# A change to a kernel

A Trainium2 kernel in raw Bass. Each change is traced through the code before it is run; then its result is given, and at the end why.

## The inputs

From the reference program:

~~~python
kernel_name = 'mk_adj_resnorm_d2_adj_r2_100cc3'
~~~

The reference program's inputs, by name, type and shape:

~~~text
x: float32 [8, 1024, 64]
adj: float32 [1024, 1024]
L0_gnn_weight: float32 [320, 64]
L0_gnn_bias: float32 [64]
L1_gnn_Wh: float32 [8, 64, 128]
L1_gnn_bh: float32 [8, 128]
L1_gnn_W_out: float32 [1024, 64]
L1_gnn_b_out: float32 [64]
~~~

## The kernel

This version passes the check below. Parts that the changes do not touch are left out, as marked.

~~~python
from contextlib import ExitStack
import concourse.bass as bass
from concourse import mybir
P = 128
ALU = mybir.AluOpType
ACT = mybir.ActivationFunctionType
F32 = mybir.dt.float32
F32R = mybir.dt.float32r
I32 = mybir.dt.int32
AX_X = mybir.AxisListType.X
NEG_INF = -1e16
NEVER = 1e30
LOWEST = -3e38
SLOPE = 0.01
EPS = 1e-5
BANK = 512
class Job:
    def __init__(self, pair, odd, shift=0):
        n = odd + shift
        self.pair = pair + n // 2
        self.odd = n % 2
        self.at = (pair, odd)
    def back(self, n):
        return Job(self.at[0], self.at[1], -n)
    def count(self, each, plus=0):
        return self.pair * (2 * each) + (self.odd * each + plus)
def wait(eng, sem, value):
    if isinstance(value, int) and value <= 0:
        return
    eng.wait_ge(sem, value)
def program(nc, x, adj, w0, b0, wh, bh, wout, bout, out):
    B, N, C = x.shape
    H, _, D = wh.shape
    NT = N // P
    HT = NT // 2
    JOBS1 = B * H
    JOBS = JOBS1 + B
    assert 2 * C == P and D == P and N == 2 * BANK and H % 2 == 0 and B % 2 == 0
    with ExitStack() as ctx:
        def sb(name, shape, dt=F32, to=ctx):
            return to.enter_context(nc.sbuf_tensor(name, shape, dt))
        def sem(name):
            return ctx.enter_context(nc.semaphore(name))
        x1_dram = nc.dram_tensor("x1_scratch", [B, P, NT * C], F32, kind="Internal").ap()
# ... lines 45 to 57 left out
def prologue(nc, ctx, sem, env):
    x, adj, w0, b0, wh, bh, bout = (env[k] for k in ("x", "adj", "w0", "b0", "wh", "bh", "bout"))
    B, N, C, H, NT = (env[k] for k in ("B", "N", "C", "H", "NT"))
# ... lines 61 to 63 left out
    BC = B * C
    NP = B // 2
    assert B == NT and B == H
    with ExitStack() as tmp:
        def sb(name, shape, dt=F32):
            return tmp.enter_context(nc.sbuf_tensor(name, shape, dt))
        bank = tmp.enter_context(nc.psum_tensor("pro_psum", [P, 8, BANK], F32))
# ... lines 71 to 83 left out
        stat = sb("stat", [P, 2, 4, B])
# ... lines 85 to 119 left out
        s_x1 = sem("p_x1")
# ... lines 121 to 134 left out
        def adj_banks(t):
            return bank[:, 2 * (t % 2):2 * (t % 2) + 2, :].rearrange("p a (j n) -> p (a j) n", n=P)
        def x1_banks(t):
            return bank[:, 4 + 2 * (t % 2):6 + 2 * (t % 2), :].rearrange("p a (b n) -> p (a b) n", n=P)
        def u_banks(t):
            return bank[:, 4 * (t % 2):4 * (t % 2) + 4, 0:4 * C].rearrange("p b (k n) -> p b k n", k=2)
        m_bank = bank[:, 6, :].rearrange("p (h k c) -> p h k c", k=2, c=C)
        @block.sync
        def _(sp):
            for t in range(NT):
                sp.dma_start(graph[:, t, :], adj[t * P:(t + 1) * P, :]).then_inc(s_adj[t], 16)
            for t in range(NT):
                sp.wait_ge(s_x1, t + 1)
                sp.dma_start(x1_dram.rearrange("b p (t c) -> p t b c", c=C)[:, t], x1[:, t % 2, :, 0]
                             ).then_inc(s_st[t % 2], 16)
            sp.wait_ge(s_mlo, 1)
            sp.dma_start(m_now[:].bitcast(F32), m_table[:, 0].bitcast(F32).rearrange("p k c -> p (k c)")
                         ).then_inc(s_mfirst, 16)
            for k in range(2):
                sp.wait_ge(s_st[k], 16 * (NT // 2))
            sp.wait_ge(s_mfirst, 16)
        @block.scalar
        def _(act):
            for k in range(2):
                act.dma_start(wk[k * C:(k + 1) * C], w0.rearrange("(k c) o -> c k o", c=C)).then_inc(s_wk, 16)
            for b in range(B):
                act.dma_start(x0[:, :, b * C:(b + 1) * C],
                              x[b].rearrange("(t p) c -> p t c", p=P)).then_inc(s_x[b // 2], 16)
            act.dma_start(bias0[:], b0.rearrange("(a c) -> a c", a=1).broadcast_to([P, C])).then_inc(s_w, 16)
            act.dma_start(out_bias[:], bout.rearrange("(a c) -> a c", a=1).broadcast_to([P, C])).then_inc(s_w, 16)
            act.dma_start(w_rows, wh.rearrange("h c d -> c h d")).then_inc(s_w, 16)
            act.dma_start(bias_rows[:], bh).then_inc(s_w, 16)
# ... lines 167 to 188 left out
            def high_part(t):
                act.wait_ge(s_t1, t + 1)
                nc.scalar.activation(x_hi[:, :, t * P:(t + 1) * P], x1_banks(t), ACT.Copy).then_inc(s_hi, 1)
# ... lines 192 to 198 left out
        @block.gpsimd
        def _(pool):
            nc.gpsimd.memset(ident[:], 0.0)
            nc.gpsimd.memset(wbd[:], 0.0)
            nc.gpsimd.memset(sel[:], 0.0)
            nc.gpsimd.memset(half[:], -0.5).then_inc(s_blank, 1)
            pool.wait_ge(s_blank, 1)
            nc.gpsimd.affine_select(out=ident[:], in_=ident[:], compare_op=ALU.not_equal, fill=1.0, base=0,
                                    pattern=[[-1, P]], channel_multiplier=1).then_inc(s_id, 1)
            pool.wait_ge(s_w, 64)
            for t in range(NT):
                pool.wait_ge(s_ud, t + 1)
                nc.gpsimd.tensor_tensor(x0[:, t].rearrange("p (b c) -> p b c", b=B),
                                        x0[:, t].rearrange("p (b c) -> p b c", b=B),
                                        bias0[:].rearrange("p (a c) -> p a c", a=1).broadcast_to([P, B, C]),
                                        ALU.add).then_inc(s_own, 1)
            for t in range(NT):
                pool.wait_ge(s_sum, t + 1)
                nc.gpsimd.tensor_scalar(stat[:, t % 2, 1], stat[:, t % 2, 0], -1.0 / C, 0.0,
                                        ALU.mult, ALU.add).then_inc(s_lp, 1)
                pool.wait_ge(s_ssq, t + 1)
                nc.gpsimd.tensor_scalar(stat[:, t % 2, 3], stat[:, t % 2, 2], 1.0 / C, EPS,
                                        ALU.mult, ALU.add).then_inc(s_lp, 1)
                pool.wait_ge(s_lp, 3 * t + 2)
                nc.gpsimd.tensor_tensor(stat[:, t % 2, 3], stat[:, t % 2, 3], half[:], ALU.pow).then_inc(s_lp, 1)
        @block.vector
        def _(dve):
            dve.wait_ge(s_id, 1)
            nc.vector.tensor_tensor(dup[:], ident[:, 0:C], ident[:, C:P], ALU.add).then_inc(s_setup, 1)
            dve.wait_ge(s_setup, 1)
            for k in range(2):
# ... lines 230 to 235 left out
            for k, part in enumerate(diagonal):
                nc.vector.tensor_tensor(wbd[part, 2, k, :], wk[part, 1, :], wk[part, 3, :], ALU.add).then_inc(s_wbd, 1)
                nc.vector.tensor_tensor(wbd[part, 1, k, :], wk[part, 2, :], wk[part, 4, :], ALU.add).then_inc(s_wbd, 1)
            dve.wait_ge(s_wbd, 4)
            for k, part in enumerate(diagonal):
# ... lines 241 to 243 left out
            for k, part in enumerate(diagonal):
                nc.vector.tensor_tensor(wbd[part, 1, k, :], wbd[part, 1, k, :], wbd[part, 1, k, :],
                                        ALU.add).then_inc(s_wbd, 1)
            for t in range(NT):
                dve.wait_ge(s_ahi, t + 1)
# ... lines 249 to 257 left out
            for t in range(NT):
                nc.vector.tensor_reduce(lows[:, t:t + 1], graph[:, t, :], AX_X, ALU.min).then_inc(s_bad, 1)
                dve.wait_ge(s_vhi, t + 1)
                nc.vector.tensor_tensor(v_lo[:, t], bank[:, t % 2, :], v_hi[:, t].bitcast(F32),
                                        ALU.subtract).then_inc(s_vlo, 1)
            for t in range(NT):
                nc.vector.tensor_tensor(diag_tiles[:, t, :], graph[:, t, t * P:(t + 1) * P], ident[:],
                                        ALU.mult).then_inc(s_bad, 1)
            dve.wait_ge(s_bad, 2 * NT)
            nc.vector.reduce_sum(diag[:], diag_tiles, AX_X).then_inc(s_bad, 1)
            nc.vector.tensor_reduce(bad[:, 0:1], lows[:], AX_X, ALU.min).then_inc(s_bad, 1)
            dve.wait_ge(s_bad, 2 * NT + 2)
            nc.vector.tensor_reduce(bad[:, 1:2], diag[:], AX_X, ALU.min).then_inc(s_bad, 1)
            nc.vector.tensor_scalar(bad[:, 2:3], bad[:, 0:1], 0.0, None, ALU.is_lt).then_inc(s_bad, 1)
            dve.wait_ge(s_bad, 2 * NT + 4)
            nc.vector.scalar_tensor_tensor(out=bad[:, 3:4], in0=bad[:, 1:2], scalar=0.0, in1=bad[:, 2:3],
                                           op0=ALU.is_le, op1=ALU.max).then_inc(s_bad, 1)
            def residual(t):
                dve.wait_ge(s_av, NT + t + 1)
                if t == 0:
                    dve.wait_ge(s_own, NT)
                nc.vector.tensor_tensor(resid[:, t % 2].rearrange("p b c -> p (b c)"), bank[:, t % 2, :], x0[:, t],
                                        ALU.add).then_inc(s_r, 1)
                dve.wait_ge(s_r, t + 1)
                nc.vector.reduce_sum(stat[:, t % 2, 0], resid[:, t % 2], AX_X).then_inc(s_sum, 1)
            def low_part(t):
                dve.wait_ge(s_hi, t + 1)
                nc.vector.tensor_tensor(x_lo[:, :, t * P:(t + 1) * P], x1_banks(t),
                                        x_hi[:, :, t * P:(t + 1) * P].bitcast(F32), ALU.subtract).then_inc(s_lo, 1)
            residual(0)
            for t in range(NT):
                k = t % 2
                dve.wait_ge(s_lp, 3 * t + 1)
                if t >= 1:
                    dve.wait_ge(s_x1, t)
                nc.vector.tensor_tensor(cen[:, k], resid[:, k],
                                        stat[:, k, 1].rearrange("p (b c) -> p b c", c=1).broadcast_to([P, B, C]),
                                        ALU.add).then_inc(s_cen, 1)
                if t >= 2:
                    low_part(t - 2)
                if t == 0:
# ... lines 299 to 301 left out
                    dve.wait_ge(s_badt, 1)
                    nc.vector.tensor_reduce(badrow[:], bank[0:1, 2, 0:P], AX_X, ALU.max).then_inc(s_bad, 1)
                    dve.wait_ge(s_bad, 2 * NT + 6)
                    nc.vector.tensor_copy(general[0:1, :], badrow[:]).then_inc(s_bad, 1)
                dve.wait_ge(s_sq, t + 1)
                nc.vector.reduce_sum(stat[:, k, 2], sq[:, k], AX_X).then_inc(s_ssq, 1)
                if t + 1 < NT:
                    residual(t + 1)
# ... lines 310 to 315 left out
                nc.vector.tensor_tensor(x1[:, k], cen[:, k].rearrange("p b (k c) -> p b k c", k=1).broadcast_to([P, B, 2, C]),
                                        stat[:, k, 3].rearrange("p (b k c) -> p b k c", c=1, k=1).broadcast_to([P, B, 2, C]),
                                        ALU.mult).then_inc(s_x1, 1)
            low_part(NT - 1)
        @block.tensor
        def _(pe):
# ... lines 322 to 371 left out
            def turn_x1(t):
                pe.wait_ge(s_x1, t + 1)
                if t >= 2:
                    pe.wait_ge(s_lo, t - 1)
                for b in range(B):
                    last = nc.tensor.transpose(x1_banks(t)[:, b, :], x1[:, t % 2, b].rearrange("p k c -> p (k c)"),
                                               ident[:])
                last.then_inc(s_t1, 1)
# ... lines 380 to 395 left out
def attention(nc, ctx, sem, env):
    wh, wout, out = (env[k] for k in ("wh", "wout", "out"))
    B, N, C, H, D, NT, HT, JOBS1, JOBS = (env[k] for k in ("B", "N", "C", "H", "D", "NT", "HT", "JOBS1", "JOBS"))
# ... lines 399 to 401 left out
    def sb(name, shape, dt=F32):
        return ctx.enter_context(nc.sbuf_tensor(name, shape, dt))
    def ps(name, shape):
        return ctx.enter_context(nc.psum_tensor(name, shape, F32))
# ... lines 406 to 427 left out
    recip = sb("recip", [P, 2, NT])
    fin, fin2 = (head_neg[:, k].rearrange("p (t c) -> p t c", c=C) for k in range(2))
    x1_b, y_out = (head_act[:, k].rearrange("p (t c) -> p t c", c=C) for k in range(2))
    h_now = m_table[:].rearrange("p h k c -> p (h k c)").bitcast(F32)
    stat = sb("fstat", [P, 4, NT])
    idle = sb("idle", [P, NT])
    consts = sb("consts", [P, 5, NT])
    s_scores = sem("scores_ready")
    s_gated = sem("gated_ready")
    s_shift = sem("shift_ready")
    s_exp = sem("exp_ready")
    s_prob = sem("prob_ready")
    s_turned = sem("turned_ready")
    s_prob_t = sem("prob_t_ready")
    s_mixed = sem("mixed_ready")
    s_recip = sem("recip_ready")
    s_rst = sem("recip_stored")
    s_rbc = [sem(f"recip_spread{a}") for a in range(2)]
    s_norm = sem("mixed_n_ready")
    s_post = sem("post_product_ready")
    s_raw = sem("head_split_ready")
    s_act = sem("head_act_ready")
    s_out1 = sem("wout_product_ready")
    s_acc = sem("h_acc_ready")
    s_zero = sem("h_acc_zeroed")
    s_y = sem("y_product_ready")
    s_yraw = sem("y_raw_ready")
    s_yhi = sem("y_high_ready")
    s_ylow = sem("y_low_ready")
    s_ylo = [sem(f"y_low_moved{k}") for k in range(2)]
    s_h = sem("h_product_ready")
    s_hhi = sem("h_high_ready")
    s_hlo = sem("h_low_ready")
    s_hsp = sem("h_parts_spread")
    s_hrow = sem("h_rows_product_ready")
    s_hrc = sem("h_rows_ready")
    s_fin = sem("fin_ready")
    s_fd = sem("final_steps_dve")
    s_fs = sem("final_sums")
    s_fp = sem("final_steps_pool")
    s_m = sem("m_loaded")
    s_xr = [sem(f"x_rows_loaded{k}") for k in range(2)]
    s_wl = [sem(f"w_loaded{k}") for k in range(2)]
    s_x1 = sem("x1_b_loaded")
    s_store = sem("out_stored")
    s_consts = sem("consts_ready")
    s_gen = sem("general_dve")
    def kind(n):
        return 0 if n < 0 or n >= JOBS else 1 if n < JOBS1 else 2
    def run(eng, body):
        def one(n):
            body(Job(n // 2, n % 2), kind(n + 1), kind(n), kind(n - 1), kind(n - 2))
        for n in range(2):
            one(n)
        with eng.Fori(1, JOBS1 // 2 - 1) as pair:
            for odd in range(2):
                body(Job(pair, odd), 1, 1, 1, 1)
        for n in range(JOBS1 - 2, JOBS1 + 2):
            one(n)
        with eng.Fori(JOBS1 // 2 + 1, JOBS // 2 - 1) as pair:
            for odd in range(2):
                body(Job(pair, odd), 2, 2, 2, 2)
        for n in range(JOBS - 2, JOBS + 2):
            one(n)
    def pair_ahead(job):
        return job.odd == 0 and not (isinstance(job.pair, int) and job.pair >= JOBS1 // 2 - 1)
    def own_rows(job):
        return slice(job.odd * C, (job.odd + 1) * C)
    def batch(job, k):
        return job.pair // (H // 2) if k == 1 else (job.pair - JOBS1 // 2) * 2 + job.odd
    def head(job):
        return (job.pair % (H // 2)) * 2 + job.odd
    recip_dram = nc.dram_tensor("recip_scratch", [2, N], F32, kind="Internal").ap()
    block = ctx.enter_context(nc.Block())
    @block.sync
    def _(sp):
        def load_m(pair):
            sp.wait_ge(s_y, pair * 2)
            sp.dma_start(m_now[:].bitcast(F32),
                         m_table[:, pair % (H // 2)].bitcast(F32).rearrange("p k c -> p (k c)")).then_inc(s_m, 16)
        def move_low(job):
            sp.wait_ge(s_ylow, job.count(2, 2))
            other = slice((1 - job.odd) * C, (2 - job.odd) * C)
            sp.dma_start(y_parts[other, job.odd].bitcast(F32), y_raw[own_rows(job), :]).then_inc(s_ylo[job.odd], 16)
        def load_rows(job):
            wait(sp, s_mixed, job.count(2, -2))
            sp.dma_start(x_rows[:, job.odd], x1_dram[batch(job, 1)]).then_inc(s_xr[job.odd], 16)
        def load_weights(job):
            wait(sp, s_out1, job.count(1, -1))
            sp.dma_start(bias_now[:, job.odd], head_bias[:, head(job)]).then_inc(s_wl[job.odd], 16)
            for k in range(2):
                sp.dma_start(w_now[k * C:(k + 1) * C, job.odd], wh[head(job)]).then_inc(s_wl[job.odd], 16)
            sp.dma_start(wout_now[:, job.odd], wout.rearrange("(h d) c -> h d c", h=H)[head(job)]
                         ).then_inc(s_wl[job.odd], 16)
        def spread_recip(job, a):
            row = recip_dram[job.odd, a * BANK:(a + 1) * BANK]
            sp.wait_ge(s_recip, job.count(2, a + 1))
            with nc.allow_non_contiguous_dma(reason="512 numbers"):
                sp.dma_start(row.rearrange("(t p) -> p t", p=P), recip[:, job.odd, a * HT:(a + 1) * HT]
                             ).then_inc(s_rst, 16)
            sp.wait_ge(s_rst, job.count(32, 16 * a + 16))
            sp.dma_start(recip_b[:, a], row.rearrange("(k n) -> k n", k=1).broadcast_to([P, BANK])
                         ).then_inc(s_rbc[a], 16)
        def body(job, nxt, now, bef, bef2):
            if now == 1 and pair_ahead(job):
                load_m(job.pair + 1)
            if now == 1:
                load_rows(job)
            if bef:
                spread_recip(job.back(1), 1)
            if nxt == 1:
                move_low(job.back(-1))
            if now == 1:
                load_weights(job)
            if now:
                spread_recip(job, 0)
            if bef2 == 2:
                j2 = job.back(2)
                b = batch(j2, 2)
                sp.wait_ge(s_fd, j2.count(5, 5 - 5 * JOBS1))
                sp.dma_start(out[b].rearrange("(t p) c -> p t c", p=P), y_out).then_inc(s_store, 16)
            if bef == 2:
                j1 = job.back(1)
                if isinstance(j1.pair, int) and j1.pair == JOBS1 // 2 and j1.odd == 0:
                    sp.wait_ge(s_out1, JOBS1)
                wait(sp, s_fd, j1.count(5, 0 - 5 * JOBS1))
                sp.dma_start(x1_b.rearrange("p t c -> p (t c)"), x1_dram[batch(j1, 2)]).then_inc(s_x1, 16)
        move_low(Job(0, 0))
        run(sp, body)
        sp.wait_ge(s_store, 16 * B)
    @block.tensor
    def _(pe):
        def y_product(pair, a):
            cols = slice(a * BANK, (a + 1) * BANK)
            b = pair // (H // 2)
            nc.tensor.matmul(small[:], m_now[:], x_hi[:, b, cols], start=True, stop=False)
            nc.tensor.matmul(small[:], m_now[:], x_lo[:, b, cols], start=False, stop=True).then_inc(s_y, 1)
        def h_product(job, a):
            b = batch(job, 2)
            pe.wait_ge(s_acc, b * H + H)
            nc.tensor.matmul(small[:], sel[:, a], h_acc[:, b], start=True, stop=True).then_inc(s_h, 1)
        def post_product(job, k, a):
            pe.wait_ge(s_norm, job.count(2, a + 1))
            if k == 1:
                pe.wait_ge(s_wl[job.odd], job.pair * 64 + 64)
                nc.tensor.matmul(small[:], w_now[:, job.odd], mixed_n[:], start=True,
                                 stop=True).then_inc(s_post, 1)
            else:
                for i in range(HT):
                    last = nc.tensor.matmul(small[:, i * C:(i + 1) * C], mixed_n[:, i * P:(i + 1) * P],
                                            dup[:], start=True, stop=True)
                last.then_inc(s_post, 1)
        def post_free(job, k, a):
            if k == 1:
                wait(pe, s_raw, job.count(2, a + 1))
            elif k == 2:
                pe.wait_ge(s_fin, job.count(2, a + 1 - 2 * JOBS1))
        def body(job, nxt, now, bef, bef2):
            j1, j2, jn = job.back(1), job.back(2), job.back(-1)
            def mix(t):
                a, pair = t // HT, t % HT
                if pair == 0:
                    pe.wait_ge(s_prob_t, j1.count(NT, a * HT + HT))
                    wait(pe, s_norm, j1.count(2, a))
                if t == 0:
                    if bef == 1:
                        pe.wait_ge(s_xr[j1.odd], j1.pair * 16 + 16)
                    else:
                        pe.wait_ge(s_hrc, j1.count(1, 1 - JOBS1))
                for e in range(2):
                    m = 2 * pair + e
                    last = nc.tensor.matmul(mixed[e * C:(e + 1) * C, :], x_rows[:, j1.odd, m * C:(m + 1) * C],
                                            prob_t[:, a, m, :], start=(pair == 0), stop=(pair == HT - 1))
                if pair == HT - 1:
                    last.then_inc(s_mixed, 1)
            for t in range(NT):
                if bef and t % HT == HT - 1:
                    mix(t)
                if now:
                    wait(pe, s_gated, job.count(NT, t - 1))
                    if t == 0 and now == 1:
                        pe.wait_ge(s_yhi, job.count(1, 1))
# ... lines 610 to 622 left out
                if (t >= 3 and now) or (t < 3 and bef):
                    pe.wait_ge(s_prob, job.count(NT, t - 2))
                    wait(pe, s_prob_t, job.count(NT, t - 3))
                    for m in range(NT):
                        last = nc.tensor.transpose(turned[:, m, :], prob[:, (t - 3) % 4, m * P:(m + 1) * P], ident[:])
                    last.then_inc(s_turned, 1)
                if t == 1 and bef2:
                    post_free(j2, bef2, 0)
                    post_product(j2, bef2, 1)
                if t == 3 and bef2 == 1:
                    pe.wait_ge(s_act, j2.count(2, 2))
                    for a in range(2):
                        last = nc.tensor.matmul(small[a * C:(a + 1) * C, :], wout_now[:, j2.odd], head_act[:, a],
                                                start=True, stop=True)
                    last.then_inc(s_out1, 1)
                if t == 3 and now == 2:
                    if bef2 == 1:
                        pe.wait_ge(s_acc, j2.count(1, 1))
                    else:
                        post_free(j2, bef2, 1)
                    for i in range(HT):
                        last = nc.tensor.transpose(small[:, i * P:(i + 1) * P], h_now[:, i * P:(i + 1) * P], ident[:])
                    last.then_inc(s_hrow, 1)
                if t == (4 if nxt == 2 else 5) and bef2 == 1:
                    pe.wait_ge(s_acc, j2.count(1, 1))
                if t in (5, 6) and now == 1 and pair_ahead(job):
                    if t == 5:
                        pe.wait_ge(s_m, job.pair * 16 + 16)
                    else:
                        pe.wait_ge(s_yraw, job.pair * 2 + 3)
                    y_product(job.pair + 1, t - 5)
                if t in (4, 5) and nxt == 2:
                    if t == 4 and now == 2:
                        pe.wait_ge(s_hrc, job.count(1, 1 - JOBS1))
                    wait(pe, s_hhi, jn.count(2, t - 4 - 2 * JOBS1))
                    h_product(jn, t - 4)
                if t == 7 and bef:
                    if now == 1 and pair_ahead(job):
                        pe.wait_ge(s_yraw, job.pair * 2 + 4)
                    elif nxt == 2:
                        pe.wait_ge(s_hhi, jn.count(2, 2 - 2 * JOBS1))
                    elif nxt == 0:
                        post_free(j2, bef2, 1)
                        if now == 2:
                            pe.wait_ge(s_hrc, job.count(1, 1 - JOBS1))
                    post_product(j1, bef, 0)
                if bef and t % HT == 0:
                    mix(t)
# ... lines 671 to 675 left out
    def _(act):
        def y_copy(pair, a):
            act.wait_ge(s_y, pair * 2 + (a + 1))
            nc.scalar.activation(y_raw[:, a * BANK:(a + 1) * BANK], small[:], ACT.Copy).then_inc(s_yraw, 1)
        def y_high(job):
            rows = own_rows(job)
            act.wait_ge(s_yraw, job.pair * 2 + 2)
            nc.scalar.activation(y_parts[rows, job.odd], y_raw[rows, :], ACT.Copy).then_inc(s_yhi, 1)
        def h_high(job, a):
            cols = slice(a * BANK, (a + 1) * BANK)
            act.wait_ge(s_h, job.count(2, a + 1 - 2 * JOBS1))
            wait(act, s_hrow, job.count(1, -JOBS1))
            rows = slice(a * C, (a + 1) * C)
            nc.scalar.activation(h_now[rows, :], small[rows, :], ACT.Copy)
            nc.scalar.activation(y_parts[:, job.odd, cols], small[:], ACT.Copy)
            if isinstance(job.pair, int) and job.pair == JOBS1 // 2 and job.odd == 0:
                act.wait_ge(s_ylo[1], JOBS1 // 2 * 16)
            wait(act, s_hlo, job.count(2, a - 1 - 2 * JOBS1))
            nc.scalar.activation(y_raw[:, cols], small[:], ACT.Copy).then_inc(s_hhi, 1)
        def head_out(job, a):
            act.wait_ge(s_post, job.count(2, a + 1))
            wait(act, s_out1, job.count(1, 0))
            nc.scalar.activation(head_act[:, a], small[:], ACT.Relu, bias=bias_now[:, job.odd, 0:1], scale=1.0)
            nc.scalar.activation(head_neg[:, a], small[:], ACT.Relu, bias=bias_now[:, job.odd, 1:2],
                                 scale=-SLOPE).then_inc(s_raw, 1)
        def body(job, nxt, now, bef, bef2):
            j1, j2, jn = job.back(1), job.back(2), job.back(-1)
            for t in range(NT):
                if (t >= 1 and now) or (t < 1 and bef):
                    act.wait_ge(s_shift, job.count(NT, t))
                    wait(act, s_turned, job.count(NT, t - 4))
                    k = (t - 1) % NT
                    nc.scalar.activation(prob[:, k % 4], gated[:, k % 2], ACT.Exp, bias=neg_max[:, k:k + 1],
                                         scale=1.0).then_inc(s_exp, 1)
                if (t >= 3 and now) or (t < 3 and bef):
                    k = (t - 3) % NT
                    act.wait_ge(s_turned, job.count(NT, t - 2))
                    if k % HT == 0:
                        wait(act, s_mixed, (job if t >= 3 else j1).count(2, k // HT - 1))
                    nc.scalar.activation(prob_t[:, k // HT, :, (k % HT) * P:(k % HT + 1) * P], turned[:],
                                         ACT.Copy).then_inc(s_prob_t, 1)
                if t == 1 and bef2 == 1:
                    head_out(j2, 1)
                if t == 3 and now == 2:
                    act.wait_ge(s_hrow, job.count(1, 1 - JOBS1))
                    act.wait_ge(s_mixed, job.count(2, -2))
                    nc.scalar.activation(x_rows[:, job.odd].rearrange("p (a i c) -> p i a c", a=2, c=C),
                                         small[:].rearrange("p (i a c) -> p i a c", a=2, c=C),
                                         ACT.Copy).then_inc(s_hrc, 1)
                if t == 1 and nxt == 1:
                    y_high(jn)
                if t in (5, 6) and now == 1 and pair_ahead(job):
                    if t == 5:
                        act.wait_ge(s_ylo[1], job.pair * 16 + 16)
                    y_copy(job.pair + 1, t - 5)
                if t in (4, 5) and nxt == 2:
                    h_high(jn, t - 4)
                if t == 7 and bef == 1:
                    head_out(j1, 0)
        for a in range(2):
            y_copy(0, a)
        y_high(Job(0, 0))
        run(act, body)
    @block.gpsimd
    def _(pool):
        nc.gpsimd.memset(h_acc[:], 0.0).then_inc(s_zero, 1)
        for k, value in enumerate((-1.0, -0.5, -1.0 / C, 1.0 / C, EPS)):
            nc.gpsimd.memset(consts[:, k], value).then_inc(s_consts, 1)
        pool.wait_ge(s_consts, 5)
        def y_low(job, a, shifts):
            rows, cols = own_rows(job), slice(a * BANK, (a + 1) * BANK)
            pool.wait_ge(s_yhi, job.count(1, 1))
            wait(pool, s_shift, shifts)
            nc.gpsimd.tensor_tensor(y_raw[rows, cols], y_raw[rows, cols], y_parts[rows, job.odd, cols].bitcast(F32),
                                    ALU.subtract).then_inc(s_ylow, 1)
            pool.wait_ge(s_ylow, job.count(2, a + 1))
        def h_low(job, a, shifts):
            cols = slice(a * BANK, (a + 1) * BANK)
            pool.wait_ge(s_hsp, job.count(4, 2 * a + 2 - 4 * JOBS1))
            pool.wait_ge(s_shift, shifts)
            nc.gpsimd.tensor_tensor(y_parts[C:P, job.odd, cols], y_raw[C:P, cols],
                                    y_parts[C:P, job.odd, cols].bitcast(F32), ALU.subtract).then_inc(s_hlo, 1)
            pool.wait_ge(s_hlo, job.count(2, a + 1 - 2 * JOBS1))
        def leaky(job, a):
            pool.wait_ge(s_raw, job.count(2, a + 1))
            nc.gpsimd.tensor_tensor(head_act[:, a], head_act[:, a], head_neg[:, a], ALU.subtract).then_inc(s_act, 1)
        def body(job, nxt, now, bef, bef2):
            j1, j2, jn = job.back(1), job.back(2), job.back(-1)
            for t in range(NT):
                if now:
                    pool.wait_ge(s_gated, job.count(NT, t + 1))
                    nc.gpsimd.tensor_tensor(neg_max[:, t:t + 1], row_max[:, t:t + 1], consts[:, 0, 0:1], ALU.mult)
                    nc.gpsimd.tensor_scalar(mask_at[:, t:t + 1], row_max[:, t:t + 1], 0.0, NEVER, ALU.is_le,
                                            ALU.mult).then_inc(s_shift, 1)
                if t in (2, 3) and nxt == 1:
                    y_low(jn, t - 2, job.count(NT, t + 1))
                if t == 2 and bef2 == 1:
                    leaky(j2, 1)
                if t in (4, 5) and nxt == 2:
                    h_low(jn, t - 4, job.count(NT, t + 1))
                if t == 7 and bef == 1:
                    leaky(j1, 0)
                if bef2 == 2 and t == 3:
                    pool.wait_ge(s_fs, j2.count(2, 1 - 2 * JOBS1))
                    nc.gpsimd.tensor_tensor(stat[:, 1], stat[:, 0], consts[:, 2], ALU.mult).then_inc(s_fp, 1)
                if bef2 == 2 and t == 4:
                    pool.wait_ge(s_fs, j2.count(2, 2 - 2 * JOBS1))
                    nc.gpsimd.tensor_tensor(stat[:, 3], stat[:, 2], consts[:, 3], ALU.mult).then_inc(s_fp, 1)
                    pool.wait_ge(s_fp, j2.count(4, 2 - 4 * JOBS1))
                    nc.gpsimd.tensor_tensor(stat[:, 3], stat[:, 3], consts[:, 4], ALU.add).then_inc(s_fp, 1)
                    pool.wait_ge(s_fp, j2.count(4, 3 - 4 * JOBS1))
                    nc.gpsimd.tensor_tensor(stat[:, 3], stat[:, 3], consts[:, 1], ALU.pow).then_inc(s_fp, 1)
        for a in range(2):
            y_low(Job(0, 0), a, 0)
        run(pool, body)
    @block.vector
    def _(dve):
        def h_parts(job, a):
            cols = slice(a * BANK, (a + 1) * BANK)
            dve.wait_ge(s_hhi, job.count(2, a + 1 - 2 * JOBS1))
            nc.vector.tensor_scalar(x_hi[:, batch(job, 2), cols], y_parts[:, job.odd, cols].bitcast(F32), 1.0, None,
                                    ALU.mult).then_inc(s_hsp, 1)
            nc.vector.tensor_tensor(x_lo[:, batch(job, 2), cols], y_raw[:, cols],
                                    y_parts[:, job.odd, cols].bitcast(F32), ALU.subtract).then_inc(s_hsp, 1)
        def reciprocals(job, a):
            dve.wait_ge(s_prob, job.count(NT, a * HT + HT))
            cols = slice(a * HT, (a + 1) * HT)
            nc.vector.reciprocal(recip[:, job.odd, cols], row_sum[:, job.odd, cols]).then_inc(s_recip, 1)
        def normalise(job, a):
            dve.wait_ge(s_mixed, job.count(2, a + 1))
            dve.wait_ge(s_rbc[a], job.count(16, 16))
            wait(dve, s_post, job.count(2, a))
            nc.vector.tensor_tensor(mixed_n[:], mixed[:], recip_b[:, a], ALU.mult).then_inc(s_norm, 1)
        def accumulate(job):
            dve.wait_ge(s_out1, job.count(1, 1))
            wait(dve, s_acc, job.count(1, 0))
            b = batch(job, 1)
            nc.vector.tensor_tensor(h_acc[:, b], small[:], h_acc[:, b], ALU.add).then_inc(s_acc, 1)
        def final_rows(job, a):
            dve.wait_ge(s_post, job.count(2, a + 1))
            if isinstance(job.pair, int):
                wait(dve, s_fd, job.count(5, 1 - 5 * JOBS1 - 5))
            else:
                dve.wait_ge(s_gated, job.count(NT, 2 * NT))
            nc.vector.tensor_tensor(fin[:, a * HT:(a + 1) * HT, :],
                                    small[:, 0:HT * C].rearrange("p (t c) -> p t c", c=C),
                                    out_bias[:].rearrange("p (a c) -> p a c", a=1).broadcast_to([P, HT, C]),
                                    ALU.add).then_inc(s_fin, 1)
        def spread(row):
            return row.rearrange("p (t c) -> p t c", c=1).broadcast_to([P, NT, C])
        def final_steps(job, part):
            n = job.count(1, -JOBS1)
            if part == 0:
                dve.wait_ge(s_fin, n * 2 + 2)
                wait(dve, s_fd, n * 5)
                nc.vector.scalar_tensor_tensor(out=fin2, in0=fin, scalar=SLOPE, in1=fin, op0=ALU.mult,
                                               op1=ALU.max).then_inc(s_fd, 1)
                dve.wait_ge(s_fd, n * 5 + 1)
                dve.wait_ge(s_x1, n * 16 + 16)
                nc.vector.tensor_tensor(fin2, fin2, x1_b, ALU.add).then_inc(s_fd, 1)
                dve.wait_ge(s_fd, n * 5 + 2)
                nc.vector.reduce_sum(stat[:, 0], fin2, AX_X).then_inc(s_fs, 1)
            elif part == 1:
                dve.wait_ge(s_fp, n * 4 + 1)
                dve.wait_ge(s_fs, n * 2 + 1)
                nc.vector.tensor_tensor(fin2, fin2, spread(stat[:, 1]), ALU.add).then_inc(s_fd, 1)
                dve.wait_ge(s_fd, n * 5 + 3)
                wait(dve, s_store, n * 16)
                nc.vector.tensor_tensor(y_out, fin2, fin2, ALU.mult).then_inc(s_fd, 1)
                dve.wait_ge(s_fd, n * 5 + 4)
                nc.vector.reduce_sum(stat[:, 2], y_out, AX_X).then_inc(s_fs, 1)
            else:
                dve.wait_ge(s_fp, n * 4 + 4)
                dve.wait_ge(s_fs, n * 2 + 2)
                nc.vector.tensor_tensor(y_out, fin2, spread(stat[:, 3]), ALU.mult).then_inc(s_fd, 1)
        def pipeline(general_graph):
            def body(job, nxt, now, bef, bef2):
                j1, j2, jn = job.back(1), job.back(2), job.back(-1)
                for t in range(NT):
                    if t == 2 and bef:
                        reciprocals(j1, 1)
                    if t == 6 and now:
                        reciprocals(job, 0)
                    if (t >= 2 and now) or (t < 2 and bef):
                        k = (t - 2) % NT
                        dve.wait_ge(s_exp, job.count(NT, t - 1))
                        nc.vector.scalar_tensor_tensor(
                            out=prob[:, k % 4], in0=gated[:, k % 2], scalar=mask_at[:, k:k + 1], in1=prob[:, k % 4],
                            op0=ALU.not_equal, op1=ALU.mult,
                            accum_out=row_sum[:, (job if t >= 2 else j1).odd, k:k + 1]).then_inc(s_prob, 1)
                    if t == 0 and bef2:
                        normalise(j2, 1)
                    if t == 0 and bef2 == 2:
                        final_rows(j2, 0)
                    if t == 2 and bef2 == 2:
                        final_rows(j2, 1)
                    if t == 3 and bef2 == 2:
                        final_steps(j2, 0)
                    if t == (4 if nxt == 2 else 5) and bef2 == 1:
                        accumulate(j2)
                    if t == 4 and bef:
                        normalise(j1, 0)
                    if t == 4 and bef2 == 2:
                        final_steps(j2, 1)
                    if t in (5, 6) and nxt == 2:
                        h_parts(jn, t - 5)
                    if t == 6 and bef2 == 2:
                        final_steps(j2, 2)
                    if now:
                        n = job.count(2 * NT, 2 * t)
                        dve.wait_ge(s_scores, job.count(NT, t + 1))
                        wait(dve, s_prob, job.count(NT, t - 1))
                        nc.vector.memset(idle[:, t:t + 1], 0.0)
                        ins = nc.vector.tensor_tensor_reduce(
                            out=gated[:, t % 2], in0=scores[:, t % 2], in1=graph[:, t], scale=1.0, scalar=LOWEST,
                            op0=ALU.mult, op1=ALU.max, accum_out=row_max[:, t:t + 1])
                        if not general_graph:
                            ins.then_inc(s_gated, 1)
                        else:
                            ins.then_inc(s_gen, 1)
                            dve.wait_ge(s_gen, n + 1)
                            zeros = prob[:, t % 4]
                            nc.vector.tensor_scalar(zeros, gated[:, t % 2], 0.0, NEG_INF, ALU.is_equal,
                                                    ALU.mult).then_inc(s_gen, 1)
                            dve.wait_ge(s_gen, n + 2)
                            nc.vector.memset(idle[:, t:t + 1], 0.0)
                            nc.vector.tensor_tensor_reduce(
                                out=gated[:, t % 2], in0=gated[:, t % 2], in1=zeros, scale=1.0, scalar=LOWEST,
                                op0=ALU.add, op1=ALU.max, accum_out=row_max[:, t:t + 1]).then_inc(s_gated, 1)
            run(dve, body)
        dve.wait_ge(s_zero, 1)
        flag = dve.value_load(general[0:1, 0:1], min_val=0, max_val=1)
        with dve.If(flag == 0):
            pipeline(False)
        with dve.Else():
            pipeline(True)
_INS = ['x', 'adj', 'L0_gnn_weight', 'L0_gnn_bias', 'L1_gnn_Wh', 'L1_gnn_bh', 'L1_gnn_W_out', 'L1_gnn_b_out']
def kernel(**inputs):
# ... lines 914 to 919 left out
    for name in _INS:
        a = _np.ascontiguousarray(inputs[name])
        arrays[f"in_{name}"] = a
        args.append(nc.dram_tensor(f"in_{name}", a.shape, _mybir.dt.from_np(a.dtype), kind="ExternalInput").ap())
    args.append(nc.dram_tensor("out_0", inputs['x'].shape, _mybir.dt.float32, kind="ExternalOutput").ap())
    program(nc, *args)
    r = _run(nc, [arrays], core_ids=[0])
    return r.results[0]["out_0"]
~~~

## The check

Each version is built for the chip and then run in the instruction-level simulator with its race detector on. The run must end, and the outputs must be finite and agree with the reference within bounds. A version can fail by a data race, a semaphore race, a deadlock, NaN or inf, wrong values, a read of memory that it has not written, or a refusal by the build. The simulator fills memory that was never written with NaN and refuses most reads of bytes that still belong to an earlier tile. The race detector takes semaphore waits and drains, with what follows from them, as order. Queue order serves between TensorE's matmuls and transposes, except in the row-tile case below; on another engine it does not order a compute instruction's write after an earlier compute instruction's read, whatever the distance. It also counts as data races, when nothing orders them, two engines on one PSUM bank and 32-partition quadrant, reads included; two matmuls from different row tiles of one tiling mode into one bank and quadrant; and two Pool instructions in which different Q7 cores both read or both write the same 16 partitions, the cores being counted from each operand's start partition. A wait on an engine's compute instruction covers its earlier compute instructions. Most reads of SBUF or PSUM bytes last written under another tensor's name are refused, padding included.

## Change 1, to the kernel above

~~~diff
--- before.py
+++ after.py
@@ -463,7 +463,6 @@
     s_hrc = sem("h_rows_ready")
     s_fin = sem("fin_ready")
     s_fd = sem("final_steps_dve")
-    s_fs = sem("final_sums")
     s_fp = sem("final_steps_pool")
     s_m = sem("m_loaded")
     s_xr = [sem(f"x_rows_loaded{k}") for k in range(2)]
@@ -544,13 +543,13 @@
             if bef2 == 2:
                 j2 = job.back(2)
                 b = batch(j2, 2)
-                sp.wait_ge(s_fd, j2.count(5, 5 - 5 * JOBS1))
+                sp.wait_ge(s_fp, j2.count(8, 8 - 8 * JOBS1))
                 sp.dma_start(out[b].rearrange("(t p) c -> p t c", p=P), y_out).then_inc(s_store, 16)
             if bef == 2:
                 j1 = job.back(1)
                 if isinstance(j1.pair, int) and j1.pair == JOBS1 // 2 and j1.odd == 0:
                     sp.wait_ge(s_out1, JOBS1)
-                wait(sp, s_fd, j1.count(5, 0 - 5 * JOBS1))
+                wait(sp, s_fp, j1.count(8, 0 - 8 * JOBS1))
                 sp.dma_start(x1_b.rearrange("p t c -> p (t c)"), x1_dram[batch(j1, 2)]).then_inc(s_x1, 16)
         move_low(Job(0, 0))
         run(sp, body)
@@ -759,6 +758,31 @@
         def leaky(job, a):
             pool.wait_ge(s_raw, job.count(2, a + 1))
             nc.gpsimd.tensor_tensor(head_act[:, a], head_act[:, a], head_neg[:, a], ALU.subtract).then_inc(s_act, 1)
+        def spread(row):
+            return row.rearrange("p (t c) -> p t c", c=1).broadcast_to([P, NT, C])
+        def final_step(job, part):
+            n = job.count(1, -JOBS1)
+            if part == 0:
+                pool.wait_ge(s_fd, n * 3 + 1)
+                pool.wait_ge(s_x1, n * 16 + 16)
+                nc.gpsimd.tensor_tensor(fin2, fin2, x1_b, ALU.add).then_inc(s_fp, 1)
+            elif part == 1:
+                pool.wait_ge(s_fd, n * 3 + 2)
+                nc.gpsimd.tensor_tensor(stat[:, 1], stat[:, 0], consts[:, 2], ALU.mult).then_inc(s_fp, 1)
+                pool.wait_ge(s_fp, n * 8 + 2)
+                nc.gpsimd.tensor_tensor(fin2, fin2, spread(stat[:, 1]), ALU.add).then_inc(s_fp, 1)
+                pool.wait_ge(s_fp, n * 8 + 3)
+                wait(pool, s_store, n * 16)
+                nc.gpsimd.tensor_tensor(y_out, fin2, fin2, ALU.mult).then_inc(s_fp, 1)
+            else:
+                pool.wait_ge(s_fd, n * 3 + 3)
+                nc.gpsimd.tensor_tensor(stat[:, 3], stat[:, 2], consts[:, 3], ALU.mult).then_inc(s_fp, 1)
+                pool.wait_ge(s_fp, n * 8 + 5)
+                nc.gpsimd.tensor_tensor(stat[:, 3], stat[:, 3], consts[:, 4], ALU.add).then_inc(s_fp, 1)
+                pool.wait_ge(s_fp, n * 8 + 6)
+                nc.gpsimd.tensor_tensor(stat[:, 3], stat[:, 3], consts[:, 1], ALU.pow).then_inc(s_fp, 1)
+                pool.wait_ge(s_fp, n * 8 + 7)
+                nc.gpsimd.tensor_tensor(y_out, fin2, spread(stat[:, 3]), ALU.mult).then_inc(s_fp, 1)
         def body(job, nxt, now, bef, bef2):
             j1, j2, jn = job.back(1), job.back(2), job.back(-1)
             for t in range(NT):
@@ -775,16 +799,8 @@
                     h_low(jn, t - 4, job.count(NT, t + 1))
                 if t == 7 and bef == 1:
                     leaky(j1, 0)
-                if bef2 == 2 and t == 3:
-                    pool.wait_ge(s_fs, j2.count(2, 1 - 2 * JOBS1))
-                    nc.gpsimd.tensor_tensor(stat[:, 1], stat[:, 0], consts[:, 2], ALU.mult).then_inc(s_fp, 1)
-                if bef2 == 2 and t == 4:
-                    pool.wait_ge(s_fs, j2.count(2, 2 - 2 * JOBS1))
-                    nc.gpsimd.tensor_tensor(stat[:, 3], stat[:, 2], consts[:, 3], ALU.mult).then_inc(s_fp, 1)
-                    pool.wait_ge(s_fp, j2.count(4, 2 - 4 * JOBS1))
-                    nc.gpsimd.tensor_tensor(stat[:, 3], stat[:, 3], consts[:, 4], ALU.add).then_inc(s_fp, 1)
-                    pool.wait_ge(s_fp, j2.count(4, 3 - 4 * JOBS1))
-                    nc.gpsimd.tensor_tensor(stat[:, 3], stat[:, 3], consts[:, 1], ALU.pow).then_inc(s_fp, 1)
+                if bef2 == 2 and t in (3, 4, 5):
+                    final_step(j2, t - 3)
         for a in range(2):
             y_low(Job(0, 0), a, 0)
         run(pool, body)
@@ -814,40 +830,26 @@
         def final_rows(job, a):
             dve.wait_ge(s_post, job.count(2, a + 1))
             if isinstance(job.pair, int):
-                wait(dve, s_fd, job.count(5, 1 - 5 * JOBS1 - 5))
+                wait(dve, s_fd, job.count(3, 1 - 3 * JOBS1 - 3))
             else:
                 dve.wait_ge(s_gated, job.count(NT, 2 * NT))
             nc.vector.tensor_tensor(fin[:, a * HT:(a + 1) * HT, :],
                                     small[:, 0:HT * C].rearrange("p (t c) -> p t c", c=C),
                                     out_bias[:].rearrange("p (a c) -> p a c", a=1).broadcast_to([P, HT, C]),
                                     ALU.add).then_inc(s_fin, 1)
-        def spread(row):
-            return row.rearrange("p (t c) -> p t c", c=1).broadcast_to([P, NT, C])
-        def final_steps(job, part):
+        def final_step(job, part):
             n = job.count(1, -JOBS1)
             if part == 0:
                 dve.wait_ge(s_fin, n * 2 + 2)
-                wait(dve, s_fd, n * 5)
+                wait(dve, s_fp, n * 8)
                 nc.vector.scalar_tensor_tensor(out=fin2, in0=fin, scalar=SLOPE, in1=fin, op0=ALU.mult,
                                                op1=ALU.max).then_inc(s_fd, 1)
-                dve.wait_ge(s_fd, n * 5 + 1)
-                dve.wait_ge(s_x1, n * 16 + 16)
-                nc.vector.tensor_tensor(fin2, fin2, x1_b, ALU.add).then_inc(s_fd, 1)
-                dve.wait_ge(s_fd, n * 5 + 2)
-                nc.vector.reduce_sum(stat[:, 0], fin2, AX_X).then_inc(s_fs, 1)
             elif part == 1:
-                dve.wait_ge(s_fp, n * 4 + 1)
-                dve.wait_ge(s_fs, n * 2 + 1)
-                nc.vector.tensor_tensor(fin2, fin2, spread(stat[:, 1]), ALU.add).then_inc(s_fd, 1)
-                dve.wait_ge(s_fd, n * 5 + 3)
-                wait(dve, s_store, n * 16)
-                nc.vector.tensor_tensor(y_out, fin2, fin2, ALU.mult).then_inc(s_fd, 1)
-                dve.wait_ge(s_fd, n * 5 + 4)
-                nc.vector.reduce_sum(stat[:, 2], y_out, AX_X).then_inc(s_fs, 1)
+                dve.wait_ge(s_fp, n * 8 + 1)
+                nc.vector.reduce_sum(stat[:, 0], fin2, AX_X).then_inc(s_fd, 1)
             else:
-                dve.wait_ge(s_fp, n * 4 + 4)
-                dve.wait_ge(s_fs, n * 2 + 2)
-                nc.vector.tensor_tensor(y_out, fin2, spread(stat[:, 3]), ALU.mult).then_inc(s_fd, 1)
+                dve.wait_ge(s_fp, n * 8 + 4)
+                nc.vector.reduce_sum(stat[:, 2], y_out, AX_X).then_inc(s_fd, 1)
         def pipeline(general_graph):
             def body(job, nxt, now, bef, bef2):
                 j1, j2, jn = job.back(1), job.back(2), job.back(-1)
@@ -869,18 +871,14 @@
                         final_rows(j2, 0)
                     if t == 2 and bef2 == 2:
                         final_rows(j2, 1)
-                    if t == 3 and bef2 == 2:
-                        final_steps(j2, 0)
                     if t == (4 if nxt == 2 else 5) and bef2 == 1:
                         accumulate(j2)
                     if t == 4 and bef:
                         normalise(j1, 0)
-                    if t == 4 and bef2 == 2:
-                        final_steps(j2, 1)
                     if t in (5, 6) and nxt == 2:
                         h_parts(jn, t - 5)
-                    if t == 6 and bef2 == 2:
-                        final_steps(j2, 2)
+                    if t in (3, 4, 5) and bef2 == 2:
+                        final_step(j2, t - 3)
                     if now:
                         n = job.count(2 * NT, 2 * t)
                         dve.wait_ge(s_scores, job.count(NT, t + 1))
~~~

### Trace

1. Hunks in diff order.
 - `s_fs` is deleted.
 - SP: the store of `y_out` and the reload of `x1_b` now wait on `s_fp` in units of 8, where they waited on `s_fd` in units of 5.
 - Pool gains `spread` and `final_step`, which make 8 `s_fp` increments per job over `fin2`, `x1_b`, `stat`, `y_out`. The old Pool stat blocks at t=3 and 4 go, and `final_step(j2, t - 3)` runs at t=3,4,5.
 - DVE: `final_rows` waits `s_fd` in units of 3. `final_step` keeps one scalar_tensor_tensor and two reduces, three `s_fd` per job, issued after `h_parts` at t=3,4,5.

2. Names and leftovers. The printed users of `s_fs` were the Pool blocks and DVE `final_steps`, all replaced. `spread` is gone from DVE, and the new DVE `final_step` does not call it. Pool defines its own before use. `fin2`, `x1_b`, `y_out`, `stat`, `consts` are outer names in `attention`. Nothing dangles in the printed lines. Parts of `body`, `program`, `kernel` and `adj_product` are left out.

3. Legality. The Trainium skill's PSUM page bars GpSimd from PSUM. The new Pool operands are `fin2` (from `head_neg`), `x1_b` and `y_out` (from `head_act`), `stat` and `consts`. Pool already works on `head_act`, `head_neg`, `stat` and `consts` in `leaky` and the old blocks, so all are SBUF. The ops are add, mult and pow. `spread` gives [P, NT, C] with a zero step on c, matching `fin2`, and the prologue's Pool bias add takes a broadcast of the same sort. Shapes agree.

4. Counts. Pool for job n: x1 add gives 8n+1, `stat[:, 1]` 8n+2, centring 8n+3, square 8n+4, three `stat[:, 3]` steps 8n+5 to 8n+7, the product 8n+8. DVE: 3n+1, 3n+2, 3n+3. The SP store waits `j2.count(8, 8 - 8 * JOBS1)` = 8n+8, the last write of `y_out`. The `x1_b` load for n waits 8n, after the previous job's read of it at 8(n-1)+1. n=0: no wait, but `s_out1 >= JOBS1` guards it. n=3: 24. All agree.

5. Can one semaphore value be met by different increments? `s_fp` comes from Pool alone. 8n+1 to 8n+2 is separated by `s_fd` 3n+2, which DVE issues after `s_fp` 8n+1. 8n+4 to 8n+5 is separated likewise by 3n+3. The other steps have Pool's own waits. 8n+8 to the next 8n+9 is separated because DVE waits `s_fp, n*8` before the next 3n+1. `s_fd` has DVE alone, each increment behind a Pool wait that followed the former one. No value is ambiguous.

6. Is `fin2` ordered across the engines? DVE writes it after `s_fp` 8n, the previous job's last Pool read. Pool adds `x1_b` in place after 3n+1 and after `s_x1` 16n+16. DVE reduces after 8n+1. Pool centres after 3n+2 and its own 8n+2. Pool squares after 8n+3. The product reads it after 8n+7. Every read-after-write crosses a wait, and the next overwrite is held by `wait(dve, s_fp, n * 8)`.

7. `y_out` and `stat`. The square overwrites `y_out` behind `wait(pool, s_store, n * 16)`. The DVE reduce follows 8n+4, and the product overwrites after 3n+3, so after that read. `stat[:, 0]` is rewritten only after the next job's 8n+1, past Pool's earlier read. `stat[:, 2]` is rewritten after 8n+4 of its job. `stat[:, 1]` and `stat[:, 3]` were last read before the previous 8n+8, which DVE met before the 3n+1 that Pool awaits. The write-after-read on Pool's own queue is thus closed through DVE.

8. First final job, n=0: `y_out` is `head_act[:, 1]`, last touched by `head_out`, `leaky` and the wout matmul. `leaky` gives `s_act`, PE waits on it, `s_out1` follows, and DVE `accumulate` waits `s_out1` one body before its `final_step(0)`. Pool's wait on `s_fd` 1 inherits that. `head_neg[:, 1]` as `fin2` is covered by the same chain on DVE.

9. `final_rows` overwrites `fin`. With an int job it waits 3n-2 = 3(n-1)+1, the previous scalar_tensor_tensor that read `fin`. With a register job it waits `s_gated` for the whole following job, and DVE issued the previous scalar_tensor_tensor before that body's gated(7). Both close.

10. Deadlock, body with nxt=now=bef=bef2=2. Pool t=3: gated(3) comes after DVE issued its part 0, so 3n+1 arrives. `x1_b` was requested at the end of SP's previous body, after 8n of `s_fp`, reached in that body. DVE t=4 waits 8n+1, available.
 Pool t=4: `h_low(jn, 0)` stands before part 1 and waits `s_hsp`, which DVE gives only at t=5. Does DVE t=5 first wait on Pool part 1? No: `h_parts(jn, t-5)` precedes `final_step(j2, t - 3)`. `h_parts` needs `s_hhi` from ACT at t=4, whose exp needs `s_shift` through t=3, issued by Pool before its part 0. DVE's probability step at t=5 needs exp k=3, also from ACT t=4. PE's `h_product` at t=4 needs `s_hrc` from t=3. So `h_parts` proceeds, `h_low` passes, part 1 gives 8n+4, and DVE part 2 passes.
 Pool t=5 then waits gated(5), issued after part 2. `h_low(jn, 1)` waits for DVE t=6 `h_parts`, which does not wait on Pool part 2. The ring is open.

11. SP's side. In this body the store waits 8n+8 after `spread_recip(job, 0)`, which needs DVE t=6 `reciprocals`; DVE t=6 does not wait on the store. Pool part 1 waits only the previous store, issued one body earlier, past its 8n. No cycle.

12. Tail n=JOBS and JOBS+1: now=0, so no gated waits and no `h_low`. DVE 3n+1, Pool 8n+1, DVE 3n+2, Pool 8n+4, DVE 3n+3, Pool 8n+8 alternate. At JOBS-1 nxt=0 also removes `h_low`. Each side is issued in the order the other needs, and SP ends on `s_store` 16·B.

13. Q7 cores. `h_low` starts at partition C=64, so its cores differ from those of the new 128-partition steps. Before `h_low(jn, 1)` the wait on `s_shift` for t=5 covers part 1's instructions; before `h_low(jn, 0)` the one for t=4 covers part 0. After it, `pool.wait_ge(s_hlo, ...)` precedes the final step. The new steps themselves start at partition 0 and also carry their own waits where one reads another.

14. Values. The chain is unchanged: leaky, plus x1, minus mean, square, mean square plus EPS, power -0.5, product. `consts` 2, 3, 4, 1 are -1/C, 1/C, EPS, -0.5.

15. Weighing: no fault on any schedule traced. The riskiest new access is Pool's part 1 behind `h_low` while DVE part 2 waits on it, closed by `h_parts(jn, t-5)` standing before `final_step(j2, t - 3)`. The forecast is that the version passes.

Verdict before the run: it passes the check (chance of passing: 91 in 100).

### Result

The version passed the check.

## Why change 1 passed

A near version deadlocked:

~~~text
DeadlockException: Deadlock detected!
simulate(): machine quiescent with 14 timeline(s) still parked — deadlock:
  Core 0: DVE waits for PL, PL waits for DVE.
  The program has branches, so an instruction said to be still to come may never run.
  Core 0: DVE is stuck at I-6020 (TensorReduce, kernel.py:852): final_steps_pool (Sem183) is 1 and must be >= 4. PL I-5009 (TensorTensor, kernel.py:768) adds 1 on each pass of its loop, and PL is stuck in that loop at I-5020; 47 more instructions would add to it.
[cut]
~~~

From that version to this one:

~~~diff
--- before.py
+++ after.py
@@ -872,6 +872,4 @@
                     if t == 2 and bef2 == 2:
                         final_rows(j2, 1)
-                    if t in (3, 4, 5) and bef2 == 2:
-                        final_step(j2, t - 3)
                     if t == (4 if nxt == 2 else 5) and bef2 == 1:
                         accumulate(j2)
@@ -880,4 +878,6 @@
                     if t in (5, 6) and nxt == 2:
                         h_parts(jn, t - 5)
+                    if t in (3, 4, 5) and bef2 == 2:
+                        final_step(j2, t - 3)
                     if now:
                         n = job.count(2 * NT, 2 * t)
~~~

The place most easily broken is the DVE/Pool exchange at t=4 and t=5. Pool's `h_low(jn, t - 4)` stands before `final_step(j2, t - 3)` at t=4 and waits on `s_hsp`, which only DVE's `h_parts(jn, t - 5)` at t=5 raises. DVE's part 2, also at t=5, waits `s_fp, n * 8 + 4`, which Pool's part 1 at t=4 reaches. The order on DVE decides: here `h_parts` is issued before `final_step`, so `h_low` passes, part 1 follows and part 2 is met.

The near version differs only in placing `final_step` above `accumulate`, `normalise(j1, 0)` and `h_parts`; with `bef2 == 2` only `h_parts` of these runs at t=5. Its message has DVE at a TensorReduce with `final_steps_pool` at 1, needing 4. That fits n=0, part 2: Pool had done part 0 (1) and not part 1 (2 to 4). Pool's I-5020 is not described, but it is likely `h_low`'s wait on `s_hsp`. DVE could not reach `h_parts`, so neither engine moved.

The rule comes from the code and the message: each engine's stream stops at its wait, so a producer placed after a wait that depends on it never runs. The other handoffs hold because each in-place step on `fin2`, `y_out` and `stat` follows a wait on the other engine's or its own last access, at 8 `s_fp` and 3 `s_fd` per job.

On a chip. No chip run of this version is shown, and a pass in the simulator leaves that open.

The trace in hindsight. The forecast was right. Step 10 decided it: it asked whether DVE t=5 waits on Pool part 1 before `h_parts`, and closed it with the printed order. The near version's deadlock confirms that this order is what matters. The recounted values agree: 8n+8 for the store, 8n for the `x1_b` load, 3n-2 in `final_rows`, and 8n+4 for part 2. The pass settles the checker's doubts over ordering, Pool cores and the tail for this input. Step 10 also rests on left-out lines, those that raise `s_scores` for DVE's gated steps, which the change does not touch.

To carry over. When steps of a chain are moved from one engine to another so that the two alternate, check each engine's other waits in the same loop trip: a producer the partner needs first must be issued before the wait on that partner.
